# A change to a kernel

A Trainium2 kernel in Tile. Each change is traced through the code before it is run; then its result is given, and at the end why.

## The inputs

From the reference program:

~~~python
kernel_name = 'mk_macaron_d1_jaxref_r8_0ca6c4'
~~~

The reference program's inputs, by name, type and shape:

~~~text
L0_attn_x: float32 [8, 512, 128]
L0_attn_Wq: float32 [128, 128]
L0_attn_bq: float32 [128]
L0_attn_Wk: float32 [128, 128]
L0_attn_bk: float32 [128]
L0_attn_Wv: float32 [128, 128]
L0_attn_bv: float32 [128]
L0_attn_gamma: float32 [128]
L0_attn_beta: float32 [128]
L0_ffn_ln_gamma: float32 [128]
L0_ffn_ln_beta: float32 [128]
L0_ffn_router_w: float32 [8, 128]
L0_ffn_gate_up_w: float32 [8, 768, 128]
L0_ffn_down_w: float32 [8, 128, 384]
L0_ffn_shared_gate_up_w: float32 [256, 128]
L0_ffn_shared_down_w: float32 [128, 128]
~~~

## The kernel

This version passes the check below. Lines that stand in the diff are not repeated here, as marked.

~~~python
from contextlib import ExitStack
import concourse.bass as bass
import concourse.tile as tile
from concourse import mybir
from concourse.masks import make_identity
from concourse._compat import with_exitstack
F32 = mybir.dt.float32
F16 = mybir.dt.float16
U32 = mybir.dt.uint32
I32 = mybir.dt.int32
AF = mybir.ActivationFunctionType
ALU = mybir.AluOpType
AX = mybir.AxisListType
P = 128
H = 128
NB = 8
W = 4
NE = 8
NF = 3
FF = NF * P
EW = 3 * FF
TOPK = 32
EPS = 1e-5
NEG_SLOPE = 0.01
TINY = 2.0**-126
TAKEN = -3.0e38
NG = 2
GB = NB // NG
GW = GB * W
GT = GW * P
# ... lines 31 to 39 stand in the diff
    tc: tile.TileContext,
    x: bass.AP,
    wqkvT: bass.AP,
    bqk: bass.AP,
    bv: bass.AP,
    attn_gamma: bass.AP,
    attn_beta: bass.AP,
    ffn_gb: bass.AP,
    router_wT: bass.AP,
    expert_w: bass.AP,
    sh_gate_upT: bass.AP,
    sh_downT: bass.AP,
    out: bass.AP,
):
    nc = tc.nc
    x_t = x.rearrange("b (w p) h -> b p w h", p=P)
    out_t = out.rearrange("b (w p) h -> b p w h", p=P)
    const = ctx.enter_context(tc.tile_pool(name="const", bufs=1))
    wts = ctx.enter_context(tc.tile_pool(name="wts", bufs=1))
    xpool = ctx.enter_context(tc.tile_pool(name="xpool", bufs=NB))
    grp = ctx.enter_context(tc.tile_pool(name="grp", bufs=2))
    one = ctx.enter_context(tc.tile_pool(name="one", bufs=1))
    front = ctx.enter_context(tc.tile_pool(name="front", bufs=GB))
    attn = ctx.enter_context(tc.tile_pool(name="attn", bufs=GB))
    work = ctx.enter_context(tc.tile_pool(name="work", bufs=2))
    small = ctx.enter_context(tc.tile_pool(name="small", bufs=2 * GB))
    hid = ctx.enter_context(tc.tile_pool(name="hid", bufs=3))
    gat = ctx.enter_context(tc.tile_pool(name="gat", bufs=4))
    ps_gu = ctx.enter_context(tc.tile_pool(name="ps_gu", bufs=3, space=bass.MemoryType.PSUM))
    ps_t = ctx.enter_context(tc.tile_pool(name="ps_t", bufs=1, space=bass.MemoryType.PSUM))
    ps_y = ctx.enter_context(tc.tile_pool(name="ps_y", bufs=1, space=bass.MemoryType.PSUM))
    ps_m = ctx.enter_context(tc.tile_pool(name="ps_m", bufs=3, space=bass.MemoryType.PSUM))
    dram = ctx.enter_context(tc.tile_pool(name="dram", bufs=1, space=bass.MemoryType.DRAM))
    xs = [xpool.tile([P, W, H], F32, tag="x", name=f"x_{b}") for b in range(NB)]
    for b in range(GB):
        nc.sync.dma_start(xs[b], x_t[b])
    gb = const.tile([P, 2], F32, tag="gb", name="gb")
    nc.sync.dma_start(gb, ffn_gb)
    rwT = const.tile([P, NE], F32, tag="rwT", name="rwT")
    nc.sync.dma_start(rwT, router_wT)
    gus = wts.tile([P, 2, P], F32, tag="gus", name="gu_sh")
    nc.sync.dma_start(gus, sh_gate_upT.rearrange("h (c f) -> h c f", f=P))
    dns = wts.tile([P, H], F32, tag="dns", name="dn_sh")
    nc.sync.dma_start(dns, sh_downT)
    for b in range(GB, NB):
        nc.sync.dma_start(xs[b], x_t[b])
    ew = wts.tile([P, NE * EW], F32, tag="ew", name="ew")
    for e in range(NE):
        nc.sync.dma_start(ew[:, e * EW : (e + 1) * EW], expert_w[e])
    wqkv = const.tile([P, 3, H], F32, tag="wqkv", name="wqkv")
    nc.sync.dma_start(wqkv, wqkvT.rearrange("t h o -> h t o"))
    bqk_sb = const.tile([P, 2], F32, tag="bqk", name="bqk_sb")
    nc.sync.dma_start(bqk_sb, bqk)
    bv_sb = const.tile([P, 1, H], F32, tag="bv", name="bv_sb")
    nc.sync.dma_start(bv_sb[:, 0, :], bv.to_broadcast([P, H]))
    ga_sb = const.tile([P, 1, H], F32, tag="ga", name="ga_sb")
    nc.sync.dma_start(ga_sb[:, 0, :], attn_gamma.to_broadcast([P, H]))
    be_sb = const.tile([P, 1, H], F32, tag="be", name="be_sb")
    nc.sync.dma_start(be_sb[:, 0, :], attn_beta.to_broadcast([P, H]))
    ident = const.tile([P, P], F32, tag="ident", name="ident")
    make_identity(nc, ident)
    mhalf = const.tile([P, GW], F32, tag="mhalf", name="mhalf")
    nc.gpsimd.memset(mhalf, -0.5)
    ones = const.tile([P, P], F32, tag="ones", name="ones")
    nc.gpsimd.memset(ones, 1.0)
    before = const.tile([P, P], F32, tag="before", name="before")
    nc.gpsimd.memset(before, 1.0)
    nc.gpsimd.affine_select(
        before, before, [[1, P]], ALU.is_gt, 0.0, base=0, channel_multiplier=-1
    )
    tri = const.tile([P, NE, NE], F32, tag="tri", name="tri")
    nc.gpsimd.memset(tri, 1.0)
    nc.gpsimd.affine_select(
        tri, tri, [[1, NE], [-1, NE]], ALU.is_ge, 0.0, base=0, channel_multiplier=0
    )
    zero = const.tile([1, H], F32, tag="zero", name="zero")
    nc.gpsimd.memset(zero, 0.0)
    def iota(name, shape, pattern, base=0, channel_multiplier=0, dtype=F32):
        t = const.tile(shape, dtype, tag=name, name=name)
        nc.gpsimd.iota(
            t, pattern, base=base, channel_multiplier=channel_multiplier,
            allow_small_or_imprecise_dtypes=True,
        )
        return t
    rev8 = iota("rev8", [P, 1, NE], [[0, 1], [-1, NE]], base=NE)
    lane = iota("lane", [P, 1, P], [[0, 1], [1, P]])
    tno = iota("tno", [P, 1, NTP], [[0, 1], [1, NTP]])
    fills = iota("fills", [P, 1, GW], [[0, 1], [P, GW]])
    toks = const.tile([P, 2, GW, 1], F16, tag="toks", name="toks")
    for k in range(2):
        sign = 1 - 2 * k
        nc.gpsimd.iota(
            toks[:, k], [[sign * P, GW], [0, 1]], base=sign, channel_multiplier=sign,
            allow_small_or_imprecise_dtypes=True,
        )
    spare = iota("spare", [P, NTP], [[P, NTP]], base=1 + 2 * GT, channel_multiplier=1)
    PAD = GW // 2
    csum = []
    for i in range(2):
        t = const.tile([P, PAD + GW, NE], F32, tag=f"cs{i}", name=f"csum_{i}")
        nc.gpsimd.memset(t[:, 0:PAD, :], 0.0)
        csum.append(t)
    def stats(src, name):
        st = small.tile([P, W, 6], F32, tag="st", name=f"st{name}")
        mv = small.tile([P, W, 2], F32, tag="mv", name=f"mv{name}")
        for w in range(W):
            nc.vector.bn_stats(st[:, w, :], src[:, w, :])
        for w in range(W):
            nc.vector.bn_aggr(mv[:, w, :], st[:, w, :])
        return mv
    def scales(mv, name, factor=1.0, eps=EPS):
        ve = small.tile([P, W], F32, tag="ve", name=f"ve{name}")
        nc.gpsimd.tensor_scalar(ve, mv[:, :, 1], factor, eps, ALU.mult, ALU.add)
        rstd = small.tile([P, W], F32, tag="rstd", name=f"rstd{name}")
        nc.gpsimd.tensor_tensor(rstd, ve, mhalf[:, 0:W], ALU.pow)
        return rstd
    def shifts(mv, rstd, name):
        nb = small.tile([P, W], F32, tag="nb", name=f"nb{name}")
        nc.vector.scalar_tensor_tensor(nb, mv[:, :, 0], -1.0, rstd, ALU.mult, ALU.mult)
        return nb
    def normalize(dst, src, mv, rstd):
        for w in range(W):
            nc.vector.tensor_scalar(
                dst[:, w, :], src[:, w, :], mv[:, w, 0:1], rstd[:, w : w + 1],
                ALU.subtract, ALU.mult,
            )
    def normalize_act(dst, src, rstd, nb):
        for w in range(W):
            nc.scalar.activation(
                dst[:, w, :], src[:, w, :], AF.Identity,
                bias=nb[:, w : w + 1], scale=rstd[:, w : w + 1],
            )
    def transposed(src, name, n=W):
        tp = ps_m.tile([P, W, P], F32, tag="m", name=name)
        for w in range(n):
            nc.tensor.transpose(tp[:, w, :], src[:, w, :], ident)
        return tp
    routed = {}
    class Routing:
        pass
    def begin(key, g):
        r = routed[key, g] = Routing()
        r.rows = dram.tile([1 + GT, H], F32, tag=f"n{key}{g}", name=f"rows_{key}_{g}")
# ... lines 183 to 230 stand in the diff
        full = [P, GW, NE]
        def big(tag):
            return one.tile(full, F32, tag=tag, name=f"{tag}_{key}_{g}")
        def col(tag):
            return one.tile([P, GW, 1], F32, tag=tag, name=f"{tag}_{key}_{g}")
        mx, sm, m0, m1, i0 = (col(t) for t in ("mx", "sm", "m0", "m1", "i0"))
        pr, eq, o0, o1 = (big(t) for t in ("pr", "eq", "o0", "o1"))
        nc.vector.tensor_reduce(mx[:, :, 0], lgs, AX.X, ALU.max)
        nc.vector.tensor_tensor(pr, lgs, mx.to_broadcast(full), ALU.subtract)
        nc.scalar.activation(pr, pr, AF.Exp)
        nc.vector.tensor_reduce(sm[:, :, 0], pr, AX.X, ALU.add)
# ... lines 242 to 248 stand in the diff
            nc.vector.tensor_tensor(eq, eq, rev8.to_broadcast(full), ALU.mult)
            nc.vector.tensor_reduce(i0[:, :, 0], eq, AX.X, ALU.max)
            nc.vector.tensor_tensor(
                o, rev8.to_broadcast(full), i0.to_broadcast(full), ALU.is_equal
# ... lines 253 to 261 stand in the diff
        nc.vector.tensor_copy(a[:, PAD:, :], own)
        step = 1
        while step < GW:
            nc.vector.tensor_tensor(
                c[:, PAD:, :], a[:, PAD:, :], a[:, PAD - step : PAD + GW - step, :], ALU.add
            )
            a, c = c, a
            step *= 2
        rank = ps_m.tile([P, W, P], F32, tag="m", name=f"rank_{key}_{g}")
        rank = rank.rearrange("p a b -> p (a b)")[:, 0 : (GW + 1) * NE]
# ... lines 272 to 278 stand in the diff
        nc.vector.tensor_tensor(
            cmp, cnt.to_broadcast([P, NE, GW]), fills.to_broadcast([P, NE, GW]), ALU.is_gt
        )
        tiles = one.tile([P, 1, NE], F32, tag="tiles", name=f"tiles_{key}_{g}")
        nc.vector.tensor_reduce(tiles[:, 0, :], cmp, AX.X, ALU.add)
        upto = one.tile([P, NE, NE], F32, tag="upto", name=f"upto_{key}_{g}")
        nc.vector.tensor_tensor(upto, tri, tiles.to_broadcast([P, NE, NE]), ALU.mult)
        end = one.tile([P, 1, NE], F32, tag="end", name=f"end_{key}_{g}")
        nc.vector.tensor_reduce(end[:, 0, :], upto, AX.X, ALU.add)
# ... lines 288 to 294 stand in the diff
        for k, o in ((0, o0), (1, o1)):
            nc.vector.tensor_tensor(eq, o, at, ALU.mult)
            nc.vector.tensor_reduce(posf[:, k, :], eq, AX.X, ALU.add)
        pos = one.tile([P, 2 * GW, 1], U32, tag="pos", name=f"pos_{key}_{g}")
        nc.vector.tensor_copy(pos[:, :, 0], posf.rearrange("p k w -> p (k w)"))
        lo = one.tile([P, 2 * GW, 1], U32, tag="lo", name=f"lo_{key}_{g}")
# ... lines 301 to 307 stand in the diff
            ALU.is_equal,
        )
# ... lines 310 to 316 stand in the diff
        for q in range(0, 2 * GW, part):
            lanes = work.tile([P, part, P], F16, tag="lanes", name=f"lanes_{key}_{g}_{q}")
            nc.vector.tensor_tensor(
                lanes, lane.to_broadcast([P, part, P]),
                lo[:, q : q + part, :].to_broadcast([P, part, P]), ALU.is_equal,
            )
            for j in range(part):
                i = q + j
# ... lines 325 to 331 stand in the diff
        nc.vector.scalar_tensor_tensor(r.src, signed, -1.0, signed, ALU.mult, ALU.max)
        whose = one.tile([P, NTP, NE], F32, tag="whose", name=f"whose_{key}_{g}")
        nc.vector.tensor_tensor(
            whose, end.to_broadcast([P, NTP, NE]),
            tno.rearrange("p o t -> p t o").to_broadcast([P, NTP, NE]), ALU.is_le,
        )
        ex = one.tile([P, NTP], F32, tag="ex", name=f"ex_{key}_{g}")
        nc.vector.tensor_reduce(ex, whose, AX.X, ALU.add)
        r.off = grp.tile([P, NTP], I32, tag="off", name=f"off_{key}_{g}")
        nc.vector.tensor_scalar(r.off, ex, float(NE - 1), float(EW), ALU.min, ALU.mult)
        second = one.tile([P, NTP], F32, tag="second", name=f"second_{key}_{g}")
        nc.vector.tensor_scalar(second, signed, 0.0, float(GT), ALU.is_lt, ALU.mult)
        r.dst = grp.tile([P, NTP], U32, tag="dst", name=f"dst_{key}_{g}")
        nc.vector.tensor_tensor(second, second, r.src, ALU.add)
        nobody = one.tile([P, NTP], F32, tag="nobody", name=f"nobody_{key}_{g}")
        nc.vector.scalar_tensor_tensor(nobody, signed, 0.0, spare, ALU.is_equal, ALU.mult)
        nc.vector.tensor_tensor(r.dst, second, nobody, ALU.add)
        th = col("th")
        nc.vector.tensor_tensor(th, m0, m1, ALU.subtract)
        nc.scalar.activation(th, th, AF.Tanh, scale=0.5)
# ... lines 352 to 457 stand in the diff
                nc.vector.scalar_tensor_tensor(
# ... lines 459 to 498 stand in the diff
            m8 = small.tile([P, W, 8], F32, tag="am8", name=f"am8_{b}_{r}")
            for w in range(W):
                nc.vector.max(m8[:, w, :], src[:, w, :])
# ... lines 502 to 594 stand in the diff
    from concourse.bass_utils import run_bass_kernel_spmd
    a = {k: np.asarray(v) for k, v in inputs.items()}
    down = a["L0_ffn_down_w"].transpose(0, 2, 1).reshape(NE, NF, P, H).transpose(0, 2, 1, 3)
    arrays = {
        "x": a["L0_attn_x"],
        "wqkvT": np.stack([a["L0_attn_Wq"].T, a["L0_attn_Wk"].T, a["L0_attn_Wv"].T]),
        "bqk": np.stack([a["L0_attn_bq"], a["L0_attn_bk"]], axis=1),
        "bv": a["L0_attn_bv"][None],
        "attn_gamma": a["L0_attn_gamma"][None],
        "attn_beta": a["L0_attn_beta"][None],
        "ffn_gb": np.stack([a["L0_ffn_ln_gamma"], a["L0_ffn_ln_beta"]], axis=1),
        "router_wT": a["L0_ffn_router_w"].T,
        "expert_w": np.concatenate(
            [a["L0_ffn_gate_up_w"].transpose(0, 2, 1), down.reshape(NE, P, NF * H)], axis=2
        ),
        "sh_gate_upT": a["L0_ffn_shared_gate_up_w"].T,
        "sh_downT": a["L0_ffn_shared_down_w"].T,
    }
    arrays = {f"in_{k}": np.ascontiguousarray(v) for k, v in arrays.items()}
    nc = bacc.Bacc("TRN2", target_bir_lowering=False, num_devices=1)
    args = [
        nc.dram_tensor(k, v.shape, mybir.dt.from_np(v.dtype), kind="ExternalInput").ap()
        for k, v in arrays.items()
    ]
    out = nc.dram_tensor("out_x", a["L0_attn_x"].shape, F32, kind="ExternalOutput").ap()
    with tile.TileContext(nc) as tc:
        kernel_body(tc, *args, out)
    r = run_bass_kernel_spmd(nc, [arrays], core_ids=[0])
    return r.results[0]["out_x"]
~~~

## The check

Each version is built for the chip and then run in the instruction-level simulator with its race detector on. The run must end, and the outputs must be finite and agree with the reference within bounds. A version can fail by a data race, a semaphore race, a deadlock, NaN or inf, wrong values, a read of memory that it has not written, or a refusal by the build. The simulator fills memory that was never written with NaN and refuses most reads of bytes that still belong to an earlier tile. Tile gives a tile its slot at its first write; tiles of one tag take their slots in the order in which the code first writes them, while other ready work may be reordered; a deadlock over slots is found when the kernel is built.

## Change 1, to the kernel above

~~~diff
--- before.py
+++ after.py
@@ -31,9 +31,12 @@
 NT = 2 * GT // P + NE - 1
 NTP = (NT + 3) // 4 * 4
 CH = 4
-LAG = 0
-EACH = 3
-LEAD = 0
+LAG = 4
+LEAST = 1.5
+HEAD = 1.0
+AHEAD = 12
+LAST = 5
+BUDGET = (2.5, 4.2, 4.2, 2.5)
 @with_exitstack
 def kernel_body(
     ctx: ExitStack,
@@ -183,48 +186,52 @@
         r.ys = dram.tile([1 + 2 * GT + NTP * P, H], F32, tag=f"y{key}{g}", name=f"ys_{key}_{g}")
         nc.sync.dma_start(r.rows[0:1, :], zero)
         r.lgs = grp.tile([P, GW, NE], F32, tag="lgs", name=f"lgs_{key}_{g}")
-        r.nT = {}
-    def norm(key, b, on_act):
+        r.nT, r.yg = {}, {}
+    def norm(key, b):
         g, i = divmod(b, GB)
         r = routed[key, g]
         xb = xs[b]
         nm = f"_{key}_{b}"
         mv = stats(xb, nm)
-        yield
+        yield 1.3
         rstd = scales(mv, nm, 1.0 + EPS, EPS * EPS)
-        n = front.tile([P, W, H], F32, tag="n1", name=f"n1_{key}_{b}")
-        if on_act:
-            normalize_act(n, xb, rstd, shifts(mv, rstd, nm))
-        else:
-            normalize(n, xb, mv, rstd)
+        yield 0.2
+        nb = shifts(mv, rstd, nm)
+        n = work.tile([P, W, H], F32, tag="n1", name=f"n1_{key}_{b}")
+        normalize_act(n, xb, rstd, nb)
         rows_t = r.rows[1 : 1 + GT, :].rearrange("(b w p) h -> b p w h", p=P, w=W)
         nc.sync.dma_start(rows_t[i], n)
-        yield
+        yield 0.4
         tp = transposed(n, f"nTp_{key}_{b}")
+        yield 0.2
         nT = r.nT[b] = front.tile([P, W, P], F32, tag="nT", name=f"nT_{key}_{b}")
         nc.scalar.activation(nT, tp, AF.Identity, bias=gb[:, 1:2], scale=gb[:, 0:1])
-        yield
+        yield 0.2
         lg = ps_m.tile([P, W, P], F32, tag="m", name=f"lg_{key}_{b}")
         for w in range(W):
             nc.tensor.matmul(lg[:, w, 0:NE], nT[:, w, :], rwT, start=True, stop=True)
+        yield 0.4
         nc.vector.tensor_copy(r.lgs[:, i * W : (i + 1) * W, :], lg[:, :, 0:NE])
-        yield
+        yield 0.3
     def shared(key, b):
         g = b // GB
         xb, nT = xs[b], routed[key, g].nT[b]
-        pg = ps_gu.tile([P, W, P], F32, tag="gu", name=f"pgs_{key}_{b}")
+        pg = ps_m.tile([P, W, P], F32, tag="m", name=f"pgs_{key}_{b}")
         nc.tensor.matmul(pg, gus[:, 0, :], nT, start=True, stop=True)
-        pu = ps_gu.tile([P, W, P], F32, tag="gu", name=f"pus_{key}_{b}")
-        nc.tensor.matmul(pu, gus[:, 1, :], nT, start=True, stop=True)
+        yield 0.6
         s = work.tile([P, W, P], F32, tag="ss", name=f"ss_{key}_{b}")
         nc.scalar.activation(s, pg, AF.Silu)
+        pu = ps_m.tile([P, W, P], F32, tag="m", name=f"pus_{key}_{b}")
+        nc.tensor.matmul(pu, gus[:, 1, :], nT, start=True, stop=True)
+        yield 0.6
         nc.vector.tensor_tensor(s, pu, s, ALU.mult)
-        yield
+        yield 0.7
         ysh = ps_m.tile([P, W, H], F32, tag="m", name=f"ysh_{key}_{b}")
         for w in range(W):
             nc.tensor.matmul(ysh[:, w, :], s[:, w, :], dns, start=True, stop=True)
+        yield 0.6
         nc.vector.tensor_tensor(xb, ysh, xb, ALU.add)
-        yield
+        yield 0.7
     def route(key, g):
         r = routed[key, g]
         lgs = r.lgs
@@ -242,7 +249,7 @@
         nc.vector.reciprocal(sm, sm)
         nc.vector.tensor_tensor(pr, pr, sm.to_broadcast(full), ALU.mult)
         nc.vector.scalar_tensor_tensor(pr, pr, TINY, pr, ALU.is_ge, ALU.mult)
-        yield
+        yield 0.9
         def first(o, m):
             nc.vector.tensor_reduce(m[:, :, 0], pr, AX.X, ALU.max)
             nc.vector.tensor_tensor(eq, pr, m.to_broadcast(full), ALU.is_equal)
@@ -253,9 +260,9 @@
             )
         first(o0, m0)
         nc.vector.scalar_tensor_tensor(pr, o0, -4.0, pr, ALU.mult, ALU.add)
-        yield
+        yield 1.9
         first(o1, m1)
-        yield
+        yield 1.6
         a, c = csum
         own = big("own")
         nc.vector.tensor_tensor(own, o0, o1, ALU.add)
@@ -272,7 +279,7 @@
         rank = rank.rearrange("p (w e) -> p w e", e=NE)
         nc.tensor.matmul(rank, ones, a[:, PAD - 1 :, :], start=True, stop=False)
         nc.tensor.matmul(rank[:, 0:GW, :], before, own, start=False, stop=True)
-        yield
+        yield 3.0
         cmp = one.tile([P, NE, GW], F32, tag="cmp", name=f"cmp_{key}_{g}")
         cnt = one.tile([P, NE, 1], F32, tag="cnt", name=f"cnt_{key}_{g}")
         nc.vector.tensor_copy(cnt[:, :, 0], rank[:, GW, :])
@@ -288,7 +295,7 @@
         base = one.tile([P, 1, NE], F32, tag="base", name=f"base_{key}_{g}")
         nc.vector.tensor_tensor(base, end, tiles, ALU.subtract)
         nc.vector.tensor_scalar(base, base, float(P), None, ALU.mult)
-        yield
+        yield 1.9
         at = big("at")
         nc.vector.tensor_tensor(at, rank[:, 0:GW, :], base.to_broadcast(full), ALU.add)
         posf = one.tile([P, 2, GW], F32, tag="posf", name=f"posf_{key}_{g}")
@@ -301,7 +308,7 @@
         nc.vector.tensor_scalar(lo, pos, P - 1, None, ALU.bitwise_and)
         hi = one.tile([P, 2 * GW, 1], U32, tag="hi", name=f"hi_{key}_{g}")
         nc.vector.tensor_scalar(hi, pos, 7, None, ALU.logical_shift_right)
-        yield
+        yield 2.2
         hot = one.tile([P, 2 * GW, NTP], F16, tag="hot", name=f"hot_{key}_{g}")
         nc.vector.tensor_tensor(
             hot, tno.to_broadcast([P, 2 * GW, NTP]), hi.to_broadcast([P, 2 * GW, NTP]),
@@ -310,7 +317,7 @@
         for k in range(2):
             h = hot[:, k * GW : (k + 1) * GW, :]
             nc.vector.tensor_tensor(h, h, toks[:, k].to_broadcast([P, GW, NTP]), ALU.mult)
-        yield
+        yield 2.8
         inv = ps_m.tile([P, W, P], F32, tag="m", name=f"inv_{key}_{g}")
         inv = inv.rearrange("p a b -> p (a b)")[:, 0:NTP]
         part = 8
@@ -325,7 +332,7 @@
                 nc.tensor.matmul(
                     inv, lanes[:, j, :], hot[:, i, :], start=(i == 0), stop=(i == 2 * GW - 1)
                 )
-            yield
+            yield 1.3
         r.src = grp.tile([P, NTP], U32, tag="src", name=f"src_{key}_{g}")
         signed = one.tile([P, NTP], F32, tag="signed", name=f"signed_{key}_{g}")
         nc.vector.tensor_copy(signed, inv)
@@ -352,106 +359,97 @@
         r.gates = grp.tile([P, 2, GW], F32, tag="gates", name=f"gates_{key}_{g}")
         nc.vector.tensor_scalar(r.gates[:, 0, :], th[:, :, 0], 0.25, 0.25, ALU.mult, ALU.add)
         nc.vector.tensor_scalar(r.gates[:, 1, :], th[:, :, 0], -0.25, 0.25, ALU.mult, ALU.add)
-        yield
-    def experts(key, g):
-        r = routed[key, g]
-        r.written, r.group = [], f"ys_{key}_{g}"
-        got, offs, hs, ys = {}, {}, {}, {}
-        def fetch(c):
+        yield 1.3
+    last_put = []
+    apart = const.tile([1, 1], F32, tag="apart", name="apart")
+    class Experts:
+        def __init__(self, key, g):
+            self.r, self.nm = routed[key, g], f"{key}_{g}"
+            self.got, self.offs, self.hs, self.ps, self.ys = {}, {}, {}, {}, {}
+            self.group = f"ys_{key}_{g}"
+        def fetch(self, t):
+            last_put.clear()
+            c, j = divmod(t, CH)
+            if j == 0:
+                self.got[c] = gat.tile([P, CH, H], F32, tag="xg", name=f"xg_{self.nm}_{c}")
+            nc.gpsimd.indirect_dma_start(
+                self.got[c][:, j, :], None, self.r.rows,
+                bass.IndirectOffsetOnAxis(ap=self.r.src[:, t : t + 1], axis=0),
+            )
+        def turn(self, c):
             n = min(CH, NT - c * CH)
-            xg = gat.tile([P, CH, H], F32, tag="xg", name=f"xg_{key}_{g}_{c}")
-            for j in range(n):
-                t = c * CH + j
-                nc.gpsimd.indirect_dma_start(
-                    xg[:, j, :], None, r.rows,
-                    bass.IndirectOffsetOnAxis(ap=r.src[:, t : t + 1], axis=0),
-                )
-            got[c] = xg, n
-        def turn(c):
-            xg, n = got[c]
-            tp = transposed(xg, f"xTp_{key}_{g}_{c}", n)
-            xT = gat.tile([P, CH, P], F32, tag="xT", name=f"xT_{key}_{g}_{c}")
+            tp = transposed(self.got[c], f"xTp_{self.nm}_{c}", n)
+            xT = gat.tile([P, CH, P], F32, tag="xT", name=f"xT_{self.nm}_{c}")
             nc.scalar.activation(
                 xT[:, 0:n, :], tp[:, 0:n, :], AF.Identity, bias=gb[:, 1:2], scale=gb[:, 0:1]
             )
             _, vals = nc.values_load_multi_w_load_instructions(
-                r.off[0:1, c * CH : c * CH + CH], engines=[mybir.EngineType.PE],
+                self.r.off[0:1, c * CH : c * CH + CH], engines=[mybir.EngineType.PE],
                 min_val=0, max_val=(NE - 1) * EW,
                 skip_runtime_bounds_check_because="clamped to the last expert's offset",
             )
             for j in range(n):
-                offs[c * CH + j] = vals[j]
-            got[c] = xT, n
-        def up(t):
-            xT = got[t // CH][0][:, t % CH, :]
-            o = offs[t]
-            pg = ps_gu.tile([P, FF], F32, tag="gu", name=f"pg_{key}_{g}_{t}")
+                self.offs[c * CH + j] = vals[j]
+            self.got[c] = xT
+        def up(self, t):
+            xT = self.got[t // CH][:, t % CH, :]
+            o = self.offs[t]
+            pg = ps_gu.tile([P, FF], F32, tag="gu", name=f"pg_{self.nm}_{t}")
             nc.tensor.matmul(pg, xT, ew[:, bass.ds(o, FF)], start=True, stop=True)
-            pu = ps_gu.tile([P, FF], F32, tag="gu", name=f"pu_{key}_{g}_{t}")
+            pu = ps_gu.tile([P, FF], F32, tag="gu", name=f"pu_{self.nm}_{t}")
             nc.tensor.matmul(pu, xT, ew[:, bass.ds(o + FF, FF)], start=True, stop=True)
-            s = hid.tile([P, NF, P], F32, tag="s", name=f"s_{key}_{g}_{t}")
-            sf = s.rearrange("p f t -> p (f t)")
-            nc.scalar.activation(sf, pg, AF.Silu)
-            nc.vector.tensor_tensor(sf, pu, sf, ALU.mult)
-            hs[t] = s
-        def flip(t):
-            s = hs[t]
-            tp = ps_t.tile([P, NF, P], F32, tag="t", name=f"hTp_{key}_{g}_{t}")
+            s = hid.tile([P, NF, P], F32, tag="s", name=f"s_{self.nm}_{t}")
+            nc.scalar.activation(s.rearrange("p f t -> p (f t)"), pg, AF.Silu)
+            self.hs[t], self.ps[t] = s, pu
+        def mult(self, t):
+            sf = self.hs[t].rearrange("p f t -> p (f t)")
+            nc.vector.tensor_tensor(sf, self.ps.pop(t), sf, ALU.mult)
+        def flip(self, t):
+            s = self.hs[t]
+            tp = ps_t.tile([P, NF, P], F32, tag="t", name=f"hTp_{self.nm}_{t}")
             for f in range(NF):
                 nc.tensor.transpose(tp[:, f, :], s[:, f, :], ident)
-            hT = hid.tile([P, NF, P], F32, tag="hT", name=f"hT_{key}_{g}_{t}")
+            hT = hid.tile([P, NF, P], F32, tag="hT", name=f"hT_{self.nm}_{t}")
             nc.scalar.copy(hT, tp)
-            hs[t] = hT
-        def down(t):
-            hT, o = hs.pop(t), offs[t]
+            self.hs[t] = hT
+        def down(self, t):
+            hT, o = self.hs.pop(t), self.offs[t]
             c, j = divmod(t, CH)
             if j == 0:
-                ys[c] = ps_y.tile([P, CH, H], F32, tag="y", name=f"y_{key}_{g}_{c}")
-            y = ys[c]
+                self.ys[c] = ps_y.tile([P, CH, H], F32, tag="y", name=f"y_{self.nm}_{c}")
             for f in range(NF):
                 nc.tensor.matmul(
-                    y[:, j, :], hT[:, f, :], ew[:, bass.ds(o + 2 * FF + f * H, H)],
+                    self.ys[c][:, j, :], hT[:, f, :], ew[:, bass.ds(o + 2 * FF + f * H, H)],
                     start=(f == 0), stop=(f == NF - 1),
                 )
-            if j == CH - 1 or t == NT - 1:
-                yb = gat.tile([P, CH, H], F32, tag="yb", name=f"yb_{key}_{g}_{c}")
-                nc.scalar.copy(yb[:, 0 : j + 1, :], y[:, 0 : j + 1, :])
-                for i in range(j + 1):
-                    u = c * CH + i
-                    put = nc.gpsimd.indirect_dma_start(
-                        r.ys, bass.IndirectOffsetOnAxis(ap=r.dst[:, u : u + 1], axis=0),
-                        yb[:, i, :], None,
-                    )
-                    put = put.ins
-                    tc.declare_no_dep(put, group=r.group, reason="rows of other tokens")
-                    tc.add_to_no_dep_group(r.group, put)
-                    r.written.append(put)
-        chunks = (NT + CH - 1) // CH
-        ahead = 3
-        for c in range(min(ahead, chunks)):
-            fetch(c)
-        for t in range(NT + 2):
-            if t < NT:
-                if t % CH == 0:
-                    c = t // CH
-                    turn(c)
-                    if c + ahead < chunks:
-                        fetch(c + ahead)
-                up(t)
-            if 0 <= t - 1 < NT:
-                flip(t - 1)
-            if 0 <= t - 2 < NT:
-                down(t - 2)
-            yield
+        def bring(self, c):
+            n = min(CH, NT - c * CH)
+            yb = gat.tile([P, CH, H], F32, tag="yb", name=f"yb_{self.nm}_{c}")
+            nc.scalar.copy(yb[:, 0:n, :], self.ys[c][:, 0:n, :])
+            self.ys[c] = yb
+        def put(self, t):
+            c, j = divmod(t, CH)
+            if last_put:
+                nc.gpsimd.memset(apart, 0.0)
+            last_put.append(t)
+            put = nc.gpsimd.indirect_dma_start(
+                self.r.ys, bass.IndirectOffsetOnAxis(ap=self.r.dst[:, t : t + 1], axis=0),
+                self.ys[c][:, j, :], None,
+            ).ins
+            tc.declare_no_dep(put, group=self.group, reason="rows of other tokens")
+            tc.add_to_no_dep_group(self.group, put)
+    def load(key, b):
+        g, i = divmod(b, GB)
+        r = routed[key, g]
+        yg = r.yg[b] = gat.tile([P, 2, W, H], F32, tag="yg", name=f"yg_{key}_{b}")
+        ys_t = r.ys[1 : 1 + 2 * GT, :].rearrange("(k b w p) h -> b k p w h", k=2, p=P, w=W)
+        for k in range(2):
+            nc.sync.dma_start(yg[:, k], ys_t[i, k])
     def combine(key, b):
         g, i = divmod(b, GB)
         r = routed[key, g]
         xb = xs[b]
-        yg = gat.tile([P, 2, W, H], F32, tag="yg", name=f"yg_{key}_{b}")
-        ys_t = r.ys[1 : 1 + 2 * GT, :].rearrange("(k b w p) h -> b k p w h", k=2, p=P, w=W)
-        for k in range(2):
-            nc.sync.dma_start(yg[:, k], ys_t[i, k])
-        yield
+        yg = r.yg[b]
         for w in range(W):
             for k in range(2):
                 q = i * W + w
@@ -459,40 +457,44 @@
                     xb[:, w, :], yg[:, k, w, :], r.gates[:, k, q : q + 1], xb[:, w, :],
                     ALU.mult, ALU.add,
                 )
-        yield
+            if w % 2:
+                yield 1.4
     def attention(b):
         xb = xs[b]
         h = attn.tile([P, W, H], F32, tag="h", name=f"ha_{b}")
         mv = stats(xb, f"_a_{b}")
-        yield
+        yield 1.3
         rstd = scales(mv, f"_a_{b}")
+        yield 0.2
         normalize_act(h, xb, rstd, shifts(mv, rstd, f"_a_{b}"))
         nc.gpsimd.tensor_tensor(xb, xb, be_sb.to_broadcast([P, W, H]), ALU.add)
-        yield
+        yield 0.5
         tp = transposed(h, f"hTp_{b}")
+        yield 0.3
         hT = attn.tile([P, W, P], F32, tag="a0", name=f"haT_{b}")
         nc.scalar.copy(hT, tp)
-        yield
-        qkT = []
+        yield 0.3
+        qkT, pqk = [], []
         for i, s in enumerate("qk"):
             pq = ps_m.tile([P, W, P], F32, tag="m", name=f"p{s}_{b}")
             nc.tensor.matmul(pq, wqkv[:, i, :], hT, start=True, stop=True)
+            yield 0.4
             t = attn.tile([P, W, P], F32, tag=f"a{i + 1}", name=f"{s}T_{b}")
             nc.scalar.activation(t, pq, AF.Identity, bias=bqk_sb[:, i : i + 1])
             qkT.append(t)
-        yield
+        pv = ps_m.tile([P, W, H], F32, tag="m", name=f"pv_{b}")
+        for w in range(W):
+            nc.tensor.matmul(pv[:, w, :], hT[:, w, :], wqkv[:, 2, :], start=True, stop=True)
+        yield 0.4
+        v = attn.tile([P, W, H], F32, tag="v", name=f"v_{b}")
+        nc.vector.tensor_tensor(v, pv, bv_sb.to_broadcast([P, W, H]), ALU.add)
         psc = ps_m.tile([P, W, P], F32, tag="m", name=f"psc_{b}")
         for w in range(W):
             nc.tensor.matmul(psc[:, w, :], qkT[0][:, w, :], qkT[1][:, w, :], start=True, stop=True)
+        yield 0.7
         sc = attn.tile([P, W, P], F32, tag="sc", name=f"sc_{b}")
         nc.scalar.activation(sc, psc, AF.Copy, scale=float(H) ** -0.5)
-        yield
-        pv = ps_m.tile([P, W, H], F32, tag="m", name=f"pv_{b}")
-        for w in range(W):
-            nc.tensor.matmul(pv[:, w, :], hT[:, w, :], wqkv[:, 2, :], start=True, stop=True)
-        v = attn.tile([P, W, H], F32, tag="v", name=f"v_{b}")
-        nc.vector.tensor_tensor(v, pv, bv_sb.to_broadcast([P, W, H]), ALU.add)
-        yield
+        yield 0.3
         tk = attn.tile([P, W, P], F32, tag="a0", name=f"tk_{b}")
         src = sc
         for r in range(TOPK // 8):
@@ -502,93 +504,204 @@
             if r == 0:
                 nm = small.tile([P, W], F32, tag="nm", name=f"nm_{b}")
                 nc.vector.tensor_scalar(nm, m8[:, :, 0], -1.0, None, ALU.mult)
-            yield
+            yield 0.9
             for w in range(W):
                 nc.vector.match_replace(tk[:, w, :], m8[:, w, :], src[:, w, :], TAKEN)
+            src = tk
+            yield 1.1
             if r == 0:
                 for w in range(W):
                     nc.scalar.activation(
                         sc[:, w, :], sc[:, w, :], AF.Exp, bias=nm[:, w : w + 1]
                     )
-            src = tk
-            yield
         nc.vector.scalar_tensor_tensor(sc, tk, TAKEN, sc, ALU.is_equal, ALU.mult)
+        yield 0.7
+        tp = transposed(sc, f"pTp_{b}")
         rs = small.tile([P, W, 1], F32, tag="rs", name=f"rs_{b}")
         nc.vector.tensor_reduce(rs[:, :, 0], sc, AX.X, ALU.add)
         nc.vector.reciprocal(rs, rs)
-        yield
-        tp = transposed(sc, f"pTp_{b}")
+        yield 0.9
         pT = attn.tile([P, W, P], F32, tag="a1", name=f"pT_{b}")
         nc.scalar.copy(pT, tp)
-        yield
+        yield 0.3
         po = ps_m.tile([P, W, H], F32, tag="m", name=f"po_{b}")
         for w in range(W):
             nc.tensor.matmul(po[:, w, :], pT[:, w, :], v[:, w, :], start=True, stop=True)
+        yield 0.4
         o = attn.tile([P, W, H], F32, tag="a2", name=f"o_{b}")
         for w in range(W):
-            nc.scalar.activation(
-                o[:, w, :], po[:, w, :], AF.Copy, scale=rs[:, w, :]
-            )
+            nc.scalar.activation(o[:, w, :], po[:, w, :], AF.Copy, scale=rs[:, w, :])
+        yield 0.4
         nc.vector.scalar_tensor_tensor(o, o, NEG_SLOPE, o, ALU.mult, ALU.max)
+        yield 0.7
         nc.gpsimd.tensor_tensor(o, o, h, ALU.add)
-        yield
+        yield 0.3
         mv = stats(o, f"_o_{b}")
-        yield
+        yield 1.3
         rstd = scales(mv, f"_o_{b}")
+        yield 0.2
         normalize_act(o, o, rstd, shifts(mv, rstd, f"_o_{b}"))
+        yield 0.4
         nc.gpsimd.tensor_tensor(o, o, ga_sb.to_broadcast([P, W, H]), ALU.mult)
+        yield 0.3
         nc.vector.tensor_tensor(xb, xb, o, ALU.add)
-        yield
+        yield 0.7
     def chain(*gens):
         for g in gens:
             yield from g
-    def together(gens, lag=0):
-        gens, n = list(gens), 0
-        live = dict(enumerate(gens))
+    def together(gens, lag=0, least=0.0):
+        live, n = dict(enumerate(gens)), 0
         while live:
+            spent = 0.0
             for i in list(live):
                 if n >= i * lag:
                     try:
-                        next(live[i])
+                        cost = next(live[i])
                     except StopIteration:
                         del live[i]
                         continue
-                    yield
+                    spent += cost
+                    yield cost
             n += 1
-    def side(main, beside, each, lead=0):
-        for _ in range(lead):
-            next(beside, None)
-        for _ in main:
-            for _ in range(each):
-                next(beside, None)
-        for _ in beside:
-            pass
+            if live and spent < least:
+                yield least - spent
+    class Beside:
+        def __init__(self):
+            self.gens, self.credit = [], 0.0
+        def add(self, gen):
+            self.gens.append(gen)
+        def step(self):
+            while self.gens:
+                try:
+                    return next(self.gens[0])
+                except StopIteration:
+                    self.gens.pop(0)
+            return None
+        def spend(self, us):
+            self.credit += us
+            while self.credit > 0:
+                cost = self.step()
+                if cost is None:
+                    self.credit = 0.0
+                    return
+                self.credit -= cost
+        def drain(self, until=lambda: False):
+            while not until() and self.step() is not None:
+                pass
+            self.credit = 0.0
     def blocks(g):
         return range(g * GB, (g + 1) * GB)
-    def run(gen):
-        for _ in gen:
-            pass
-    def per_block(b):
-        return chain(combine(0, b), attention(b), norm(1, b, True), shared(1, b))
-    def between(g):
+    beside = Beside()
+    def attend(g):
+        for b in blocks(g):
+            load(0, b)
         begin(1, g)
-        return chain(together((per_block(b) for b in blocks(g)), LAG), route(1, g))
+        yield 2.0
+        yield from together(
+            (chain(combine(0, b), attention(b), norm(1, b)) for b in blocks(g)), LAG, LEAST
+        )
+        yield from route(1, g)
     def finish(g):
+        for b in blocks(g):
+            load(1, b)
+        yield 2.0
         for b in blocks(g):
             yield from combine(1, b)
             nc.sync.dma_start(out_t[b], xs[b])
-    for g in range(NG):
-        begin(0, g)
-    run(together(norm(0, b, False) for b in blocks(0)))
-    run(route(0, 0))
-    nc.gpsimd.tensor_scalar(dns, dns, 0.5, None, ALU.mult)
-    run(together(shared(0, b) for b in blocks(0)))
-    run(together((chain(norm(0, b, False), shared(0, b)) for b in blocks(1)), 1))
-    side(experts(0, 0), route(0, 1), 1)
-    side(experts(0, 1), between(0), EACH, LEAD)
-    side(experts(1, 0), between(1), EACH, LEAD)
-    side(experts(1, 1), finish(0), 1)
-    run(finish(1))
+    def ready(gen, stage):
+        yield from gen
+        fetchable.add(stage)
+    tc_guard = tc.manual_schedule()
+    with tc_guard:
+        for g in range(NG):
+            begin(0, g)
+        first = Beside()
+        first.add(together(norm(0, b) for b in blocks(0)))
+        first.drain()
+        fetchable = set()
+        nc.gpsimd.tensor_scalar(dns, dns, 0.5, None, ALU.mult)
+        other = Beside()
+        other.add(together((chain(shared(0, b), norm(0, b + GB)) for b in blocks(0)), 1))
+        other.add(together((shared(0, b) for b in blocks(1)), 1))
+        for _ in ready(route(0, 0), 0):
+            other.spend(HEAD)
+        stages = [(0, 0), (0, 1), (1, 0), (1, 1)]
+        ex = []
+        tiles = [(s, t) for s in range(len(stages)) for t in range(NT)]
+        asked = 0
+        def ask(n, upto):
+            nonlocal asked
+            while n and asked < min(upto, len(tiles)) and tiles[asked][0] in fetchable:
+                s, t = tiles[asked]
+                if s == len(ex):
+                    ex.append(Experts(*stages[s]))
+                ex[s].fetch(t)
+                asked += 1
+                n -= 1
+        def chunk_of(i):
+            s, t = tiles[i]
+            return s, t // CH
+        turned = set()
+        def turn(i):
+            if i < len(tiles) and chunk_of(i) not in turned:
+                s, c = chunk_of(i)
+                last = s * NT + min(NT, (c + 1) * CH)
+                if last <= asked:
+                    turned.add((s, c))
+                    ex[s].turn(c)
+        puts, brings = [], []
+        def put(n):
+            while n and puts:
+                s, t = puts.pop(0)
+                ex[s].put(t)
+                n -= 1
+        ask(AHEAD, AHEAD)
+        beside.gens = other.gens
+        beside.add(ready(route(0, 1), 1))
+        for i in range(len(tiles) + 2):
+            s, t = tiles[min(i, len(tiles) - 1)]
+            if i < len(tiles):
+                if t == NT - LAST and s + 1 < len(stages):
+                    beside.drain(lambda: s + 1 in fetchable)
+                ask(2, i + AHEAD)
+                turn(i)
+                ex[s].up(t)
+            budget = BUDGET[s]
+            for j in brings:
+                ex[j[0]].bring(j[1])
+            brings = []
+            beside.spend(budget / 2)
+            if i < len(tiles):
+                ex[s].mult(t)
+                turn(i + 2)
+            if 1 <= i <= len(tiles):
+                u, v = tiles[i - 1]
+                ex[u].flip(v)
+            put(1 if len(puts) <= CH else 2)
+            beside.spend(budget / 2)
+            if 2 <= i:
+                u, v = tiles[i - 2]
+                ex[u].down(v)
+                if v % CH == CH - 1 or v == NT - 1:
+                    c = v // CH
+                    if v == NT - 1:
+                        put(-1)
+                        ex[u].bring(c)
+                        for k in range(c * CH, NT):
+                            ex[u].put(k)
+                        if u == 0 or u == 1:
+                            beside.add(ready(attend(u), u + 2))
+                            if u == 1:
+                                beside.add(together((shared(1, b) for b in blocks(0)), 1))
+                        if u == 2:
+                            beside.add(together((shared(1, b) for b in blocks(1)), 1))
+                            beside.add(finish(0))
+                    else:
+                        brings.append((u, c))
+                        puts += [(u, k) for k in range(c * CH, (c + 1) * CH)]
+        beside.drain()
+        for _ in finish(1):
+            pass
 def kernel(**inputs):
     import numpy as np
     import concourse.bacc as bacc
~~~

### Trace

1. Hunks in order.
- Constants `LAG=4`, `LEAST`, `HEAD`, `AHEAD=12`, `LAST=5`, `BUDGET`. Unchanged: GT=2048, NT=39, NTP=40, CH=4.
- `norm`: `n1` moves from `front` to `work` (2 slots); yields split "m" writes from their reads.
- `shared`: `pg`, `pu` move from `ps_gu` to `ps_m` tag "m" (3 banks).
- `route`: yield costs only.
- `experts` becomes class `Experts`; new tile `apart`; `load` split from `combine` (tag `yg`, 4 slots).
- `attention`: `pv` moved up, Exp and the `sc` transpose moved, more yields.
- Driver: `Beside`, everything inside `tc.manual_schedule()`.

2. The main question is tag "m" with 3 slots. First writes follow code order, so if a newer "m" tile finds all three slots held, and every reader that could free one depends on that tile or stands behind work on it in a queue, there is a cycle. The Trainium skill (PSUM — Partial Sum Buffer) states that ScalarE and VectorE queues are strict FIFO and matmuls complete in program order. What `manual_schedule()` does to reordering is not among the printed lines.

3. First phase: `together(norm(0, b) for b in blocks(0))`, lag 0, four generators.
Round 2: `n1_0..n1_3` on 2 slots, all written by `normalize_act` on ScalarE. `n1_2` needs `n1_0` released, by its DMA and by the transposes of round 3 on PE into `nTp_0`. Those transposes need only `n1_0` and a free "m" slot, so `n1_2` proceeds. `n1_3` waits on `nTp_1` likewise. No cycle.
Round 3: `nTp_0..3` on 3 slots. `nTp_3` waits for the activation `nT_0` (round 4, ScalarE, behind `n1_3`). `n1_3` needs only `nTp_1`, which precedes `nTp_3` on PE. This resolves.
Round 5: `lg_0..lg_3`. Each takes the slot of an `nTp` already read in round 4, except `lg_3`, which waits on the copy of `lg_0` on VectorE in round 6; that copy depends on PE work ahead of `lg_3`. This resolves too.

4. Second phase: `route(0, 0)` with `other.spend(1.0)` after every yield; route has 11 yields (7, then 4 in the `part` loop), plus the last: 12.
`other` runs chains A..D = `shared(0,b)` then `norm(0,b+4)`, lag 1, least 0. Costs of `shared`: .6 (pg), .6 (silu, pu), .7 (mult), .6 (ysh), .7 (add).
Step sequence with running cost: A1 .6; A2 1.2, B1 1.8; A3 2.5, B2 3.1, C1 3.7; A4 4.3, B3 5.0, C2 5.6, D1 6.2; A5 6.9, B4 7.5, C3 8.2, D2 8.8; A6 10.1, B5 10.8, C4 11.4, D3 12.1.
After yield k, steps run until the cost reaches k: k=1: A1,A2; k=2: B1,A3; k=3: B2; k=4: C1,A4; k=5: B3 (perhaps C2, by rounding at 5.0); k=6: up to D1; k=7: A5,B4; k=8: C3; k=9: D2,A6; k=10: none; k=11: B5,C4; k=12: D3.

5. `rank` is written before yield 4. Order of "m" first writes: pgA, puA, pgB, puB, `rank`, pgC, yshA, puC, pgD, ...
Readers of `rank`: `tensor_copy(cnt[:, :, 0], rank[:, GW, :])` after spend 4, and `tensor_tensor(at, rank[:, 0:GW, :], ...)` after spend 5.
- `rank`: pgA, puA, pgB are read earlier, so a slot is free. Live: puB, `rank`.
- pgC takes the third slot. yshA needs one of puB (read at B3, VectorE), `rank`, pgC (read at C2). B3 comes after the `cnt` section on VectorE and depends on nothing behind yshA on PE. puB frees and yshA runs.
- C2: silu frees pgC, puC takes it. Live: `rank`, yshA, puC. `at` frees `rank`, and pgD takes that slot.
No cycle up to here.

6. After spend 6 the live tiles are yshA (reader A5), puC (reader C3), pgD (reader D2). Segment 7 writes `hot`. Spend 7: A5 frees yshA, B4 writes yshB. Live: puC, pgD, yshB.
Segment 8: `inv` is first written by a matmul on PE, and needs a slot. The readers: C3 (VectorE, spend 8), D2 (ScalarE silu, spend 9), B5 (spend 11). In VectorE order segment 8 has only `lanes_0`, then C3 follows, with its inputs complete, and frees puC. `inv` gets that slot. Live: pgD, yshB, `inv`.
Segment 9: `lanes_8` uses the second slot of tag `lanes`. D2: silu of pgD writes `ss_D`, 2 slots in `work`, held by `ss_B` (freed by B4) and `ss_C`; it proceeds, pgD frees, puD takes it. Live: yshB, `inv`, puD.
Segments 10 and 11: `lanes_16`, `lanes_24` and their matmuls precede C4 on PE. Spend 11: B5 frees yshB, yshC takes it. Segment 12 copies `inv`. The phase closes without a cycle.

7. Main loop, `inv` held across four yields while `turn` takes "m". In `attend`, `route(1,g)` runs alone in `beside`, after the `together`; only `turn` tiles intervene, and each is read at once by its activation. With lag 4, four attention chains hold at most one or two "m" tiles across one yield each; the readers come one round later. A fourth tile can be waiting on PE while the readers of the three live ones are queued: those readers depend on earlier PE work only, unless an instruction ahead of them on ScalarE or VectorE needs the blocked tile. `turn` is that case: `xTp` blocked on PE, its `xT` activation at once on ScalarE, ahead of later readers. A cycle needs three live tiles, all read on ScalarE (or behind dependent VectorE work such as `mult(t)`) when `turn` is written. The steps of one attention that end holding a tile are numbers 4, 6, 7, 8, 9 after a 2-step `combine`: chain steps 6, 8, 9, 10, 11, then 22, 24, and in `norm` 35, 37. With offsets of 4: steps (6,10), (8), (9), (11); (22,...,10,6 need offsets 12 and 16): chains at 22,18,14,10 hold two. Three never coincide, by residues mod 4: residue 2 has 6,10,22, span 16, more than 12. Mid-round mixes of n and n−1 give e.g. 11 or 10 with 6 and nothing third. At most two are held, so `turn` finds a slot.

8. The leftover of `other` in the main loop: lag 1, `norm(0,4..7)` steps 9 and 11 hold tiles, then `shared` of group 1 with lag 1. Budget is 1.25 per spend. State at loop entry: puD read at D3, yshC live. i=0 `turn` is free. Rounds 8 to 13 hold `nTp` and `lg`: A9, then B9 with A10 done, A11 with C9, B11 with D9: two, briefly three mid-round (A11, then B10 frees). In the group-1 `shared`, step 6 showed three live (ysh, pu, pg). A `turn` landing there waits for the ysh add or pu mult on VectorE; `turn(i + 2)` is written after `mult(t)`, so the VectorE reader can be reached unless it waits on ScalarE behind `xT`; `put`, `flip` do not block VectorE. The freeing adds depend on earlier matmuls. A cycle is not shown, though the margin is thin. `nT` in `front` has 4 slots: `nT_4` follows `shared(0,0)`. In layer 1, `nT_(1,0..3)` are held until `shared(1, blocks(0))`, added after `attend(1)`: `beside.add(ready(attend(u), u + 2))` precedes it. `attend(1)` runs `norm(1, 4..7)`, writing `nT_(1,4)` while all four slots hold `nT_(1,0..3)`, whose readers `pgs`, `pus` are written later.

9. Following that: `nT_(1,4)` waits on ScalarE for a slot, holding `nTp` in "m". With reordering, tag "m" still orders first writes: `lg_1_4` before `pgs_1_0`. The cycle holds on every schedule.

10. Remaining places. `rs` reads `sc` beside the PE transpose: both SBUF reads. The Exp on `sc` follows the round-0 `match_replace`. `load` follows the last `put`. `apart` is only written. `yg` loads for `finish(0)` follow `attend(1)`. SBUF shrinks with `n1`.

11. The slot cycle of step 9 is certain and is found at build, before any simulated race or value. The forecast is a deadlock over the `nT` and "m" slots.

Verdict before the run: it deadlocks (chance of passing: 4 in 100).

### Result

The version deadlocked.

~~~text
DeadlockException: Deadlock detected!
Tile nT_1_4_5095 (needed by I-5096, InstActivation from kernel.py::208) is waiting for a slot of tag 'nT' of pool 'front' (bufs=4); all of that tag's slots are held by nT_1_0_3153, nT_1_1_3252, nT_1_2_3349, nT_1_3_3416.
If the tiles on a line above must be live at the same time, raise bufs= for their tag or give some of them another tag.
  line 733, in kernel: with tile.TileContext(nc) as tc:
~~~

## Trying a fix

Step 9 of the trace found this fault. `nT_1_4` waits in `front` (bufs=4) on `nT_1_0` to `nT_1_3`, whose readers in `shared(1, blocks(0))` are queued behind `attend(1)`. A repair can put those readers first; reordering the two adds does so without the extra SBUF of `bufs=`.

~~~diff
--- before.py
+++ after.py
@@ -691,7 +691,7 @@
                             ex[u].put(k)
                         if u == 0 or u == 1:
-                            beside.add(ready(attend(u), u + 2))
                             if u == 1:
                                 beside.add(together((shared(1, b) for b in blocks(0)), 1))
+                            beside.add(ready(attend(u), u + 2))
                         if u == 2:
                             beside.add(together((shared(1, b) for b in blocks(1)), 1))
~~~

With the swap, the four `nT_1_0` to `nT_1_3` are read by the `pgs` and `pus` matmuls before `nT_1_4` is written, and `drain` still finishes `attend(1)` before stage 3 is fetched. No space is added. The remaining risk is a second cycle over tag "m", where `turn` lands among three live tiles of `shared`; the next step then frees one, so this weighs little. A hidden race elsewhere weighs more. Chance of passing: 83 in 100.

The patched version passed the check.

The run confirms the reorder: the build no longer stops over `nT`, and the rest passes, though the patched version was not run on a chip. The patch cures the fault by moving the readers ahead of the fifth tile. It gives up the head start of `attend(1)` over group 0's `shared` steps, which now precede it in `Beside`. `bufs=2 * GB` for `front` would be another place to mend, untested here.

## Why change 1 failed

The check's rule decides the case: a slot is given at the first write, and tiles of one tag are first written in code order. `Beside.step` exhausts `self.gens[0]` before the next generator, so the order of the two `add` calls is the order of the writes. The earlier kernel chained `norm(1, b, True), shared(1, b)` per block, which read each `nT` before the next group's norm.

On a chip. The build stops while the instructions are being ordered, so no program exists and nothing reaches a chip.

The trace in hindsight. Steps 8 and 9 decided it. The message bears out the `nT` tiles of step 9 but names only that tag, so the link over "m" rests on the code and on the rule that tiles of one tag are first written in code order.

Step 7 is false in "in `norm` 35, 37": `combine` has 2 steps and `attention` 30, so norm steps 4 and 6 are chain steps 36 and 38. The bound of two held tiles survives the recount. Step 8 is false in "briefly three mid-round": after A11 only the `lg` of A and the `nTp` of B are held, and B10 frees the latter before C9 writes the next, so rounds 8 to 13 hold at most two.

Step 2 left `manual_schedule()` open as unprinted, and step 9 did not depend on it. The thin "m" margin doubted in step 8 lies in lines the patched version keeps, and it gave no deadlock.

To carry over. When a change moves the consumer of a pooled tile later in a hand-written schedule, count how many tiles of that tag are written before the first one's last reader and compare the count with `bufs`. A larger count deadlocks only where the reader that would free a slot must also come after the blocked write, for example by data, by queue order or by the order of another tag; in step 3, four `nTp` tiles pass through three slots. Do this for SBUF tags kept across stages, such as `nT`, as well as for the PSUM tags.
